# A change to a kernel

A Trainium2 kernel in raw Bass. Each change is traced through the code before it is run; then its result is given, and at the end why.

## The inputs

From the reference program:

~~~python
kernel_name = 'mk_gnn_preln_d2_gnn_r8_42a9e3'
~~~

The reference program's inputs, by name, type and shape:

~~~text
x: float32 [6250, 128]
src: int32 [106250]
dst: int32 [106250]
edge_attr_64: float32 [106250, 64]
edge_weight: float32 [106250]
L0_gnn_W: float32 [128, 128]
L0_gnn_b_lin: float32 [128]
L0_gnn_alpha: float32 [1, 4, 64]
L0_gnn_bias: float32 [128]
L1_gnn_We1: float32 [64, 128]
L1_gnn_be1: float32 [128]
L1_gnn_We2: float32 [128, 128]
L1_gnn_be2: float32 [128]
L1_gnn_Wt: float32 [1, 128]
L1_gnn_bt: float32 [128]
L1_gnn_Wn1: float32 [256, 128]
L1_gnn_bn1: float32 [128]
L1_gnn_Wn2: float32 [128, 128]
L1_gnn_bn2: float32 [128]
~~~

## The kernel

This version passes the check below. Parts that the changes do not touch are left out, as marked.

~~~python
from contextlib import ExitStack
import concourse.bass as bass
from concourse import mybir
from concourse.alu_op_type import AluOpType as ALU
P = 128
N = 6250
E = 106250
CH = 128
EC = 64
HEADS = 4
HC = CH // HEADS
SH = 2
NB = (N + P - 1) // P
NPAD = NB * P
UA = 3
UNITS_A = -(-NB // UA)
X_PARTS = [(0, 1), (1, 2), (2, 4), (4, 6), (6, 8), (8, 11), (11, 14), (14, UNITS_A)]
UB = 4
UNITS = -(-NB // UB)
TG = 4
GE = TG * P
RG = 8
HALF = RG // 2
GROUPS = -(-E // (GE * RG)) * RG
TILES = GROUPS * TG
ROUNDS = GROUPS // RG
EPAD = TILES * P
RT = RG * TG
ACCW = (N + P + P - 1) // P * P
BIG = 1.0e38
EPS = 1e-5
LCOL = 5
RW = CH + SH
FW = CH + HEADS
Q4 = P // TG
RING = 3 * RG
SPAN_SIZES = [HALF] + [RG] * (ROUNDS - 1) + [HALF]
# ... lines 38 to 43 stand in the diff
WORK = UNITS_A + RAW // UA
ZERO_PARTS = 5
LINE_TILES = [g * TG for g in range(20, SPANS[TURNS - 1][0], 14)]
LINE_STEP = 15
LINE_TILES1 = [g * TG for g in range(LINE_STEP + 7, GROUPS, LINE_STEP)]
# ... lines 49 to 53 left out
ACT_BATCH = 16
# ... lines 55 to 59 left out
BATCH = 16
ENDS = [max(0, N - max(0, E - (g + 1) * GE)) // P if g < GROUPS - 1 else NB for g in range(GROUPS)]
FIRST_END = next(g for g in range(GROUPS) if ENDS[g] > 0)
PARTS = GROUPS - FIRST_END
CUTS = [0] + ENDS[FIRST_END:]
assert all(0 < y - x <= TG for x, y in zip(CUTS, CUTS[1:]))
LAST, CLOSE = TURNS - 1, TURNS - 2
STAGES = [0, SPANS[LAST][0] - FIRST_END, PARTS]
assert STAGES == [0, 9, 13] and SPANS[CLOSE][1] == RG
PART_SLOTS = 4
GP_MIXES = range(2, STAGES[1])
ACT_ROWS = 4
ACT_STEP = P // ACT_ROWS
ACT_TILES = [g * TG for g in range(ACT_STEP + 2, GROUPS, ACT_STEP)]
assert sum(SPAN_SIZES) == GROUPS and all(z % HALF == 0 for z in SPAN_SIZES)
def gnn_layers(nc, a, out, table1, table2, table3):
    fp32, bf16, i32 = mybir.dt.float32, mybir.dt.bfloat16, mybir.dt.int32
    ACT = mybir.ActivationFunctionType
    AX = mybir.AxisListType
    ds = bass.ds
    ctx = ExitStack()
    with ctx:
# ... lines 82 to 87 stand in the diff
        upper = [ctx.enter_context(nc.psum_tensor(f"bank{n}", [P, 512], fp32)) for n in range(4, 8)]
        bank = [pair[n // 2][:, n % 2, :] for n in range(4)] + [b[:, :] for b in upper]
        both_sums = [pair[n][:, :, :] for n in range(2)]
        row_sums = [bank[0], bank[2]]
        stat_sums = [bank[1], bank[3]]
        x_rows = sb("x_rows", [P, NB, CH])
        feat = sb("feat", [P, NB, FW])
# ... lines 95 to 97 left out
        acc_w = acc2[:, 1, :]
        ident = sb("ident", [P, P])
# ... lines 100 to 105 left out
        dst_first = sb("dst_first", [1, TILES], i32)
        index = sb("index", [P, TILES], i32)
        onehot = sb("onehot", [P, 2, TG, P])
# ... lines 109 to 114 stand in the diff
            rows0 = sb("rows0", [P, RING * TG, RW], st=st)
            spare = rows0[:, GROUPS % RING * TG:RING * TG, :].rearrange("p t c -> p (t c)")
            spare_after = GROUPS - GROUPS % RING
            sums_t, top, den = (spare[:, o * NB:(o + m) * NB].rearrange("p (b c) -> p b c", b=NB) for o, m in ((0, LCOL + SH), (8, HEADS), (12, HEADS)))
            parts = spare[:, 16 * NB:24 * NB].rearrange("p (k b c) -> p k b c", k=2, b=NB)
            part = spare[:, 24 * NB:24 * NB + PART_SLOTS * TG * CH].rearrange("p (k m c) -> p k m c", k=PART_SLOTS, c=CH)
# ... lines 121 to 149 left out
            edge_w = sb("edge_w", [P, 2, RT, LCOL], st=st)
# ... lines 151 to 169 left out
            x_in = [sem(f"x_in{c}") for c in range(len(X_PARTS))]
            w_in, alpha_in, blin_in, const_set, iota_done, sel_done = (
                sem(n) for n in ("w_in", "alpha_in", "blin_in", "const_set", "iota_done", "sel_done"))
            w_t, w_tc, blin_done, wa_done, wa_copied, ba_ready = (sem(n) for n in ("w_t", "w_tc", "blin_done", "wa_done", "wa_copied", "ba_ready"))
            moments_in, mean_done, std0_done, rstd_in, norm_done, normed_in, turned, copied, projected, rows_done, logits_in, table_out = (
                sem(n) for n in ("moments_in", "mean_done", "std0_done", "rstd_in", "norm_done", "normed_in", "turned", "copied", "projected", "rows_done",
                                 "logits_in", "table_out"))
            zero_done, w2_in, raw_idx_in, own_t, own_in = (sem(n) for n in ("zero_done", "w2_in", "raw_idx_in", "own_t", "own_in"))
            def starts(w):
                return min(w * UA, NB) if w < UNITS_A else (w - UNITS_A) * UA
            def size(w):
                return (NB - (UNITS_A - 1) * UA) if w == UNITS_A - 1 else UA
# ... lines 182 to 194 left out
                return bank[4 + w % 3][:, 0:size(w) * width(w)].rearrange("p (m n) -> p m n", n=width(w))
            def converted(r):
                last = (SPANS[r][0] + SPANS[r][1]) * TG
# ... lines 198 to 203 stand in the diff
                sem(n) for n in ("pen_ready", "pen_turned", "lg_kept", "lg_turned", "seg_ready", "ends_turned", "rows_ready", "carry_turned",
                                 "delta_ready", "spread", "shift_ready", "top_ready", "w_ready", "w_turned", "ew_ready", "factor_done"))
            oh0, scaled0, agg0, acc0 = (sem(n) for n in ("oh0", "scaled0", "agg0", "acc0"))
            half_in = [sem(f"half_in{s}") for s in range(RING // HALF)]
            line_in = [sem(f"line_in{s}") for s in range(LINE_SLOTS)]
            line_index_in = sem("line_index_in")
            act_row_in = [sem(f"act_row_in{s}") for s in range(2)]
            act_index0_in = sem("act_index0_in")
            sw_t, b_chain, e_in, e_done, s_t, cb_ready, ca_ready, owned, own, sums_kept, parted, mixed, gp_mixed, count_kept, tail_in = (
                sem(n) for n in ("sw_t", "b_chain", "e_in", "e_done", "s_t", "cb_ready", "ca_ready", "owned", "own", "sums_kept", "parted", "mixed", "gp_mixed",
                                 "count_kept", "tail_in"))
            def blocks_of(u):
                return slice(CUTS[u], CUTS[u + 1])
            def spread_of(u):
                return CUTS[u + 1] - CUTS[u]
            def heads(v):
                return v.rearrange("p b (h c) -> p b h c", c=HC)
            def per_head(v, u, n):
                return v[:, blocks_of(u), 0:n].unsqueeze(3).broadcast_to([P, spread_of(u), n, HC])
            def block_rows(b, u):
                return b[:, 0:spread_of(u) * P].rearrange("p (m c) -> p m c", c=CH)
            def stage(i):
# ... lines 226 to 242 stand in the diff
                elif u < GP_MIXES.start:
                    eng.wait_ge(mixed, u + 1)
                else:
# ... lines 246 to 252 left out
            def groups(r):
                return range(SPANS[r][0], SPANS[r][0] + SPANS[r][1])
            def gathered_until(g):
                own = [n for n in range((g // HALF + 1) * HALF * TG) if n // TG % RING // HALF == g % RING // HALF and n not in LINE_TILES and n not in ACT_TILES0 and n not in EMPTY]
# ... lines 257 to 259 left out
            def row_of(n):
                if n in LINE_TILES:
                    return rows_x[:, LINE_TILES.index(n) % LINE_SLOTS, :]
                if n in ACT_TILES0:
                    return rows_w[:, ACT_TILES0.index(n) % 2, :]
# ... lines 265 to 275 left out
            def first_sync(sp):
                def load_x(c):
                    u0, u1 = X_PARTS[c]
                    b0, b1 = u0 * UA, min(u1 * UA, NB)
                    sp.dma_start(x_rows[:, b0:b1, :], a["x"][b0 * P:b1 * P, :].rearrange("(b p) c -> p b c", p=P)).then_inc(x_in[c], 16)
                def halo(r):
                    at = sum(SH * pitch(q) for q in range(r))
                    sp.dma_start(dn[0:lines(r), r % 2, :], a["dst_halo"][at:at + lines(r), :]).then_inc(dn_in[r % 2], 16)
                regs = [sp.alloc_register(f"line{q}") for q in range(BATCH)]
                def line(j):
                    if j >= LINE_SLOTS:
                        sp.wait_ge(agg0, LINE_TILES[j - LINE_SLOTS] // TG + 1)
                    for o in range(0, P, BATCH):
                        sp.load(regs, line_index[0:1, j * P + o:j * P + o + BATCH])
                        for q, v in enumerate(regs):
                            row = sp.snap(v, min_val=0, max_val=N - 1)
                            sp.dma_start(rows_x[o + q:o + q + 1, j % LINE_SLOTS, :], table1[ds(row, 1), :]).then_inc(line_in[j % LINE_SLOTS], 16)
                sp.dma_start(index[:, 0:RAW], a["src_tile"][:, 0:RAW]).then_inc(raw_idx_in, 16)
                for c in range(len(X_PARTS)):
                    load_x(c)
                sp.dma_start(index[:, RAW:], a["src_tile"][:, RAW:]).then_inc(idx_in, 16)
                sp.dma_start(dst_first[:, :], a["dst_first"]).then_inc(first_in, 16)
                sp.dma_start(dst_int[:, :], a["dst_tile"]).then_inc(dst_in, 16)
                sp.dma_start(first_all[:, :], a["dst_first"].rearrange("o t -> (o t)").partition_broadcast(P)).then_inc(dst_in, 16)
# ... lines 300 to 316 left out
                for o in range(0, E % P, BATCH):
                    fill = min(BATCH, E % P - o)
                    sp.load(regs[0:fill], line_index[0:1, len(LINE_TILES) * P + o:len(LINE_TILES) * P + o + fill])
                    for q, v in enumerate(regs[0:fill]):
                        row = sp.snap(v, min_val=0, max_val=N - 1)
                        sp.dma_start(rows0[o + q:o + q + 1, SHORT % (RING * TG), :], table1[ds(row, 1), :]).then_inc(tail_in, 16)
                sp.wait_ge(w2_in, 32)
                for u in range(PARTS):
                    wait_mixed(sp, u)
                    sp.dma_start(table3[CUTS[u] * P:CUTS[u + 1] * P, :].rearrange("(b p) c -> p b c", p=P), x_rows[:, blocks_of(u), :]).then_inc(x1_out, 16)
            def first_gpsimd(gp):
# ... lines 328 to 330 left out
                gp.memset(ident[:, :], 0.0).then_inc(sel_done, 1)
                gp.wait_ge(sel_done, 1)
                gp.affine_select(out=ident[:, :], in_=ident[:, :], compare_op=ALU.not_equal, fill=1.0, base=0,
                                 pattern=[[-1, P]], channel_multiplier=1).then_inc(sel_done, 1)
                gp.memset(eps_col[:, :], EPS).then_inc(sel_done, 1)
                gp.wait_ge(raw_idx_in, 16)
                for n in range(RAW):
                    gp.indirect_dma_start(rows0[:, n, 0:CH], None, a["x"],
                                          bass.IndirectOffsetOnAxis(index[:, n:n + 1], 0)).then_inc(half_in[n // (TG * HALF)], 16)
                gp.wait_ge(idx_in, 16)
                gp.wait_ge(table_out, 16 * UNITS_A)
                for g in range(RAW // TG, GROUPS):
                    if g >= RING:
                        gp.wait_ge(agg0, g - RING + 1)
                    for n in range(g * TG, (g + 1) * TG):
                        if n not in LINE_TILES and n not in ACT_TILES0 and n not in EMPTY:
                            gp.indirect_dma_start(rows0[:, n % (RING * TG), :], None, table1,
                                                  bass.IndirectOffsetOnAxis(index[:, n:n + 1], 0)).then_inc(half_in[g % RING // HALF], 16)
                def own_product(u):
                    mine = feat[:, blocks_of(u), 0:SH * HC]
                    gp.wait_ge(cb_ready, stage_of(u) + 1)
                    gp.tensor_tensor(heads(mine), heads(mine), per_head(own_scale, u, SH), ALU.mult).then_inc(owned, 1)
                def own_term(u):
                    gp.wait_ge(owned, u + 1)
                    gp.tensor_tensor(x_rows[:, blocks_of(u), 0:SH * HC], x_rows[:, blocks_of(u), 0:SH * HC], feat[:, blocks_of(u), 0:SH * HC],
                                     ALU.add).then_inc(own, 1)
                def mix(u):
                    gp.wait_ge(parted, u + 1)
                    gp.wait_ge(own, u + 1)
                    gp.tensor_tensor(x_rows[:, blocks_of(u), :], x_rows[:, blocks_of(u), :], part[:, u % PART_SLOTS, 0:spread_of(u)],
                                     ALU.add).then_inc(gp_mixed, 1)
# ... lines 362 to 389 left out
                own_term(10)
                mix(8)
                own_product(12)
# ... lines 393 to 399 stand in the diff
                dve.memset(select_w[:, :, :], 0.0).then_inc(set_done, 1)
                dve.memset(edge_w[:, :, :, SH:SH + 1], 1.0).then_inc(set_done, 1)
                for z in sizes:
# ... lines 403 to 412 left out
                def statistics(w):
                    for c, (u0, u1) in enumerate(X_PARTS):
                        if w == u0:
                            dve.wait_ge(x_in[c], 16)
                    if w >= UNITS_A:
                        for s in range(starts(w) // (TG * HALF), (starts(w) + size(w) - 1) // (TG * HALF) + 1):
                            dve.wait_ge(half_in[s], 16 * TG * HALF)
# ... lines 420 to 430 left out
                def evacuate(w):
# ... lines 432 to 435 left out
                    dve.tensor_tensor(given(w), product(w), bias_ext[:, 0:width(w)].unsqueeze(1).broadcast_to([P, size(w), width(w)]),
                                      ALU.add).then_inc(rows_done, 1)
                    dve.wait_ge(rows_done, w + 1)
                    dve.scalar_tensor_tensor(given(w)[:, :, CH:], given(w)[:, :, CH:], 0.2, given(w)[:, :, CH:], ALU.mult, ALU.max).then_inc(logits_in, 1)
                for s in range(WORK + 4):
                    if s < WORK:
                        statistics(s)
                    if 1 <= s <= WORK:
# ... lines 444 to 449 stand in the diff
                dve.tensor_tensor(dst_rel[:, :], dst_int[:, :], first_all[:, :], ALU.subtract).then_inc(rel_done, 1)
                dve.wait_ge(bias_in, 16)
                dve.wait_ge(set_done, 5 + 2 * SH + 3 * len(sizes))
# ... lines 453 to 478 left out
                def scan_rows(r):
# ... lines 480 to 482 left out
                    note(dve.tensor_tensor_scan(fore[0:n, :], pen_f[0:n, :], bank[4][0:n, 0:P], -BIG, ALU.add, ALU.max))
                    settle()
                    dve.tensor_tensor_scan(seg_max[0:n, ::-1], pen_b[0:n, ::-1], fore[0:n, ::-1], -BIG, ALU.add, ALU.max).then_inc(seg_ready, 1)
                def scan_row_ends(r):
# ... lines 487 to 490 left out
                    dve.tensor_tensor_scan(runs[z][:, 0, :], pens[z][:, 0, :], edge_of[z][:, 0, :], -BIG, ALU.add, ALU.max).then_inc(rows_ready, 1)
                    dve.tensor_tensor_scan(runs[z][:, 1, ::-1], pens[z][:, 1, ::-1], edge_of[z][:, 1, ::-1], -BIG, ALU.add, ALU.max).then_inc(rows_ready, 1)
# ... lines 493 to 498 left out
                def full_maxima(r):
                    n = lines(r)
                    dve.wait_ge(carry_turned, r + 1)
                    note(dve.scalar_tensor_tensor(with_prev[0:n, :], head_pen[0:n, :], bank[5][0:n, CARRY:CARRY + 1], seg_max[0:n, :], ALU.add, ALU.max))
                    settle()
                    note(dve.scalar_tensor_tensor(top0[0:n, :], tail_pen[0:n, :], bank[5][0:n, CARRY + 1:CARRY + 2], with_prev[0:n, :], ALU.add, ALU.max))
                    settle()
# ... lines 506 to 513 stand in the diff
                    note(dve.tensor_scalar(acc_w[:, ds(at[0], 1)], acc_w[:, ds(at[0], 1)], factor_w[:, 0:1], None, ALU.mult))
                    settle()
                def mask(n):
                    dve.tensor_scalar(onehot[:, n // TG % 2, n % TG, :], iota_row[:, :], dst_rel[:, n:n + 1], None, ALU.is_equal).then_inc(oh0, 1)
                def add(n, v):
                    if n:
                        dve.wait_ge(acc0, n)
                    dve.tensor_tensor(acc2[:, :, ds(v, P)], acc2[:, :, ds(v, P)], both_sums[n // TG % 2][:, :, n % TG * P:(n % TG + 1) * P],
                                      ALU.add).then_inc(acc0, 1)
                def sum_group(g, at):
                    dve.wait_ge(agg0, g + 1)
                    for t in range(TG):
                        if g + 2 < GROUPS:
                            mask((g + 2) * TG + t)
                        add(g * TG + t, at[t])
# ... lines 529 to 540 left out
                    clear(3)
                    full_maxima(r)
                    clear(4)
                    dve.memset(acc2[SH * HC:, 0, NPAD:], 0.0).then_inc(zero_done, 1)
# ... lines 545 to 566 stand in the diff
                    dve.tensor_copy(count[:, s], sums_t[:, s, SH:SH + 1].rearrange("p b o -> p (b o)")).then_inc(count_kept, 1)
                def shares(i):
                    s = stage(i)
                    m = s.stop - s.start
                    dve.wait_ge(e_done, i + 1)
                    dve.tensor_tensor(den[:, s, 0:SH], sums_t[:, s, 0:SH], sum_scale[:, s, 0:SH], ALU.mult).then_inc(b_chain, 1)
                    link(dve.tensor_tensor(den[:, s, SH:], sums_t[:, s, SH:SH + 1].broadcast_to([P, m, SH]), sum_scale[:, s, SH:], ALU.mult))
                    linked[0] += 1
                    dve.wait_ge(b_chain, linked[0])
                    link(dve.tensor_tensor(den[:, s, :], den[:, s, :], own_scale[:, s, :], ALU.add))
# ... lines 577 to 579 left out
                def scaled_sums(u):
# ... lines 581 to 583 left out
                        wait_mixed(dve, u - PART_SLOTS)
                    dve.tensor_tensor(heads(part[:, u % PART_SLOTS, 0:spread_of(u)]), heads(block_rows(sum_bank(u), u)), per_head(sum_scale, u, HEADS),
                                      ALU.mult).then_inc(parted, 1)
                def mix(u):
# ... lines 588 to 619 stand in the diff
                        keep_row_penalties(LAST)
                    if k == logits_at:
                        scan_rows(LAST)
                    if k == ends_at:
# ... lines 624 to 635 stand in the diff
                shares(0)
                sum_group(g1, at[0:TG])
                scaled_sums(0)
                sum_group(g1 + 1, at[TG:2 * TG])
                scaled_sums(1)
                mix(0)
                n = (g1 + 2) * TG
                dve.wait_ge(agg0, g1 + 3)
                add(n, at[2 * TG])
                scaled_sums(2)
                add(n + 1, at[2 * TG + 1])
                mix(1)
# ... lines 648 to 664 stand in the diff
                scaled_sums(6)
                scaled_sums(7)
                scaled_sums(8)
# ... lines 668 to 676 left out
            def first_tensor(pe):
                pe.wait_ge(w_in, 16)
                pe.wait_ge(sel_done, 3)
                pe.transpose(bank[7][:, 0:P], w0[:, :], ident[:, :]).then_inc(w_t, 1)
# ... lines 681 to 685 left out
                def turn(w):
# ... lines 687 to 689 left out
                    for j in range(size(w)):
                        last = pe.transpose(row_sums[w % 2][:, j * P:(j + 1) * P], normed[:, w % 2, j, :], ident[:, :])
                    last.then_inc(turned, 1)
                def project(w):
# ... lines 694 to 698 left out
                    for j in range(size(w)):
                        last = pe.matmul(product(w)[:, j, :], feats_t[:, w % 2, j * P:(j + 1) * P], w0_ext[:, 0:width(w)], start=True, stop=True)
                    last.then_inc(projected, 1)
# ... lines 702 to 706 left out
                def turn_own(w):
# ... lines 708 to 712 left out
                    for j in range(size(w)):
                        last = pe.transpose(row_sums[w % 2][:, j * P:(j + 1) * P], feat[:, starts(w) + j, 0:CH], ident[:, :])
                    last.then_inc(own_t, 1)
# ... lines 716 to 718 left out
                def turn_penalties(r):
                    n, step = lines(r), SH * pitch(r)
                    pe.wait_ge(pen_ready, r + 1)
                    for way in range(2):
                        last = pe.transpose(bank[5][0:1, way * step:way * step + n], row_pen[0:n, way:way + 1], ident[0:n, 0:n])
                    last.then_inc(pen_turned, 1)
                def turn_logits(r):
                    n = lines(r)
                    pe.wait_ge(lg_kept, sum(len(ring_parts(q)) for q in range(r + 1)))
                    pe.transpose(bank[4][0:n, 0:P], lg_cols[SPANS[r][1]][:, 0:n], ident[:, :]).then_inc(lg_turned, 1)
                def turn_row_ends(r):
                    n, step = lines(r), SH * pitch(r)
                    pe.wait_ge(seg_ready, r + 1)
                    for way, col in enumerate((P - 1, 0)):
                        last = pe.transpose(bank[5][0:1, (2 + way) * step:(2 + way) * step + n], seg_max[0:n, col:col + 1], ident[0:n, 0:n])
                    last.then_inc(ends_turned, 1)
                def turn_carries(r):
                    n = lines(r)
                    pe.wait_ge(rows_ready, 2 * (r + 1))
                    for way in range(2):
                        last = pe.matmul(bank[5][0:n, CARRY + way:CARRY + way + 1], runs[SPANS[r][1]][:, way, 2 * way:2 * way + n], ident[0:1, 0:1], start=True, stop=True)
                    last.then_inc(carry_turned, 1)
                def spread_delta(r):
# ... lines 742 to 745 left out
                    for h in range(SH):
                        last = pe.matmul(bank[4][:, P + 1:P + 2], select_w[:, h, :], delta[:, 1, h:h + 1], start=(h == 0), stop=(h == SH - 1))
                    last.then_inc(spread, 1)
                def turn_weights(r):
                    n, step = lines(r), SH * pitch(r)
                    pe.wait_ge(w_ready, r + 1)
                    pe.transpose(bank[5][:, WCOL:WCOL + n], weights[0:n, 0, :], ident[0:n, 0:n])
                    pe.wait_ge(top_ready, r + 1)
                    pe.transpose(bank[5][:, WCOL + step:WCOL + step + n], weights[0:n, 1, :], ident[0:n, 0:n]).then_inc(w_turned, 1)
                def sum_group(r, g):
                    k = g - SPANS[r][0]
                    if k == 0:
                        pe.wait_ge(ew_ready, 2 * (r + 1))
                    pe.wait_ge(oh0, (g + 1) * TG)
                    if g >= 2:
                        pe.wait_ge(acc0, (g - 1) * TG)
                    for t in range(TG):
                        pe.matmul(stat_sums[g % 2][t * Q4:t * Q4 + LCOL, t * P:(t + 1) * P], edge_w[:, r % 2, k * TG + t, :], onehot[:, g % 2, t, :],
                                  start=True, stop=True)
                    if k == 0:
                        spread_delta(r)
                    pe.wait_ge(scaled0, (g + 1) * TG * SH)
# ... lines 768 to 789 stand in the diff
                turn_penalties(0)
                turn_logits(0)
                turn_row_ends(0)
                turn_carries(0)
                turn_weights(0)
                for r in range(1, LAST):
                    for k, g in enumerate(groups(r - 1)):
                        sum_group(r - 1, g)
                        if k == 1:
                            turn_penalties(r)
                    turn_logits(r)
                    turn_row_ends(r)
# ... lines 802 to 807 stand in the diff
                        turn_penalties(LAST)
                    if k == logits_at:
                        turn_logits(LAST)
# ... lines 811 to 820 left out
                g1 = SPANS[LAST][0]
                sum_group(LAST, g1)
                turn_sums(0)
                turn_sums(1)
                sum_group(LAST, g1 + 1)
                turn_sums(2)
                sum_group(LAST, g1 + 2)
                turn_sums(3)
                turn_stats(9)
                sum_group(LAST, g1 + 3)
# ... lines 831 to 835 left out
            def first_scalar(act):
# ... lines 837 to 843 left out
                def root(w):
                    if w == 0:
                        act.wait_ge(sel_done, 3)
# ... lines 847 to 849 left out
                def normalize(w):
# ... lines 851 to 853 left out
                    for j in range(size(w)):
                        at = w * UA + j
                        act.activation(normed[:, w % 2, j, :], taken(w)[:, j, :], ACT.Relu, scale=rstd0[:, at:at + 1],
                                       bias=shift0[:, at:at + 1]).then_inc(normed_in, 1)
# ... lines 858 to 869 left out
                act.activation(blin_rep[:, :], ident[:, :], ACT.Identity, bias=blin_col[:, 0:1], scale=0.0).then_inc(blin_done, 1)
# ... lines 871 to 887 left out
                def keep_logits(r):
# ... lines 889 to 892 left out
                    for g in groups(r)[::HALF]:
                        act.wait_ge(half_in[g % RING // HALF], gathered_until(g))
# ... lines 895 to 911 left out
                def halo(r):
                    at = sum(SH * pitch(q) for q in range(r))
                    act.wait_ge(dn_used, r - 1)
                    act.dma_start(dn[0:lines(r), r % 2, :], a["dst_halo"][at:at + lines(r), :]).then_inc(dn_in[r % 2], 16)
# ... lines 916 to 919 left out
                def keep_weights(r):
                    step = SH * pitch(r)
                    act.wait_ge(w_turned, r + 1)
                    for kind in range(2):
                        act.copy(edge_w[:, r % 2, 0:tiles(r), kind * (SH + 1):kind * (SH + 1) + SH].rearrange("p t h -> p h t"),
                                 bank[5][:, WCOL + kind * step:WCOL + (kind + 1) * step].rearrange("p (h n) -> p h n", h=SH)[:, :, 0:tiles(r)]).then_inc(ew_ready, 1)
# ... lines 926 to 934 left out
                regs = [act.alloc_register(f"line0_{q}") for q in range(ACT_BATCH)]
# ... lines 936 to 970 left out
        with ExitStack() as st:
# ... lines 972 to 1000 left out
            b_in, cleared, moments_done, mean1, std_done1, rstd_done, norm1, hrelu1, turned1_s, relu1_s, proj1, rows1 = (
                sem(n) for n in ("b_in", "cleared", "moments_done", "mean1", "std_done1", "rstd_done", "norm1", "hrelu1", "turned1_s", "relu1_s", "proj1", "rows1"))
            tail1_in = sem("tail1_in")
            table1_out = [sem(f"table1_out{q}") for q in range(PROJ_SLOTS)]
            gathered = [sem(f"gathered{k}") for k in range(RG1)]
            w1_in, base1, oh1, h1, r1, h2, gt, efd, z1, radd, r2, agg1, acc1 = (
                sem(n) for n in ("w1_in", "base1", "oh1", "h1", "r1", "h2", "gt", "efd", "z1", "radd", "r2", "agg1", "acc1"))
            ea_in = [sem(f"ea_in{h}") for h in range(2)]
            ts_in = [sem(f"ts_in{h}") for h in range(2)]
            line1_in = [sem(f"line1_in{h}") for h in range(LINE_SLOTS)]
            line_index1_in, line_added = sem("line_index1_in"), sem("line_added")
            f_done, o_done, o_out = sem("f_done"), sem("o_done"), sem("o_out")
            act_index_in, act_in = sem("act_index_in"), [sem(f"act_in{h}") for h in range(2)]
# ... lines 1014 to 1023 left out
            def held(u):
# ... lines 1025 to 1044 left out
            def second_sync(sp):
# ... lines 1046 to 1055 left out
                def load(q):
                    e0 = q * HALF * GE
                    if q >= 2:
                        sp.wait_ge(h1, HALF * (q - 1))
                        sp.wait_ge(gt, HALF * (q - 1))
                    sp.dma_start(ea[:, q % 2, :], a["ea_t"][:, e0:e0 + HALF * GE]).then_inc(ea_in[q % 2], 16)
                    sp.dma_start(ts[:, q % 2, :], a["ts"][e0:e0 + HALF * GE].partition_broadcast(P)).then_inc(ts_in[q % 2], 16)
                regs = [sp.alloc_register(f"line1_{q}") for q in range(BATCH)]
# ... lines 1064 to 1099 left out
                for i in range(PARTS):
# ... lines 1101 to 1104 left out
                    if full < b1:
                        sp.dma_start(out[full * P:N, :], x_rows[0:N - full * P, full, :]).then_inc(o_out, 16)
                sp.wait_ge(o_out, 16 * (PARTS + 1))
            def second_gpsimd(gp):
                def gather(g, table):
                    for t in range(TG):
                        n = g * TG + t
                        if n not in LINE_TILES1 and n not in ACT_TILES and n not in EMPTY:
                            gp.indirect_dma_start(rows[:, g % RG1, t, :], None, table,
                                                  bass.IndirectOffsetOnAxis(index[:, n:n + 1], 0)).then_inc(gathered[g % RG1], 16)
                gp.wait_ge(x1_out, 16 * PARTS)
# ... lines 1116 to 1130 left out
            def second_tensor(pe):
                def turn(u):
# ... lines 1133 to 1135 left out
                    for j in range(members(u)):
                        last = pe.transpose(bank[2 + u % 2][:, j * P:(j + 1) * P], normed_of(u)[:, j, :], ident[:, :])
                    last.then_inc(turned1_s, 1)
                def project(u):
# ... lines 1140 to 1142 left out
                    for j in range(members(u)):
                        last = pe.matmul(bank[4 + u % 2][:, j * P:(j + 1) * P], turned1[:, u % 2, j * P:(j + 1) * P], wn1a[:, :], start=True, stop=True)
                    last.then_inc(proj1, 1)
# ... lines 1146 to 1152 left out
                def first_product(g):
                    if g % HALF == 0:
                        pe.wait_ge(ea_in[g // HALF % 2], 16 * (g // RG + 1))
                    if g >= 2:
                        pe.wait_ge(r1, g - 1)
                    pe.matmul(bank[g % 2][:, :], we1[:, :], ea[:, g // HALF % 2, edges(g)], start=True, stop=True).then_inc(h1, 1)
# ... lines 1159 to 1163 left out
                def third_product(g):
# ... lines 1165 to 1169 left out
                    for t in range(TG):
                        last = pe.matmul(bank[4 + g % 2][:, t * P:(t + 1) * P], ef[:, g % 2, t * P:(t + 1) * P], wn1b[:, :], start=True, stop=True)
                    last.then_inc(z1, 1)
                def aggregate(g):
# ... lines 1174 to 1179 left out
                    for t in range(TG):
                        last = pe.matmul(bank[6 + g % 2][:, t * P:(t + 1) * P], msg[:, g % 2, t, :], onehot[:, g % 2, t, :], start=True, stop=True)
                    last.then_inc(agg1, 1)
                def last_product(s):
# ... lines 1184 to 1187 left out
                    for j, b in enumerate(range(CUTS[g - FIRST_END], CUTS[g - FIRST_END + 1])):
                        last = pe.matmul(bank[6 + g % 2][:, j * P:(j + 1) * P], acc[:, b * P:(b + 1) * P], wn2[:, :], start=True, stop=True)
                    last.then_inc(f_done, 1)
                skewed(((0, first_product), (1, second_product), (2, third_product), (3, aggregate)), last_product)
                last_product(GROUPS + 3)
            def second_scalar(act):
# ... lines 1194 to 1201 left out
                def normalize(u):
# ... lines 1203 to 1205 left out
                    for j in range(members(u)):
                        at = u * UB + j
                        act.activation(normed_of(u)[:, j, :], taken1(u)[:, j, :], ACT.Relu, scale=rstd1[:, at:at + 1],
                                       bias=shift1[:, at:at + 1]).then_inc(hrelu1, 1)
# ... lines 1210 to 1216 left out
                for u in range(PARTS):
# ... lines 1218 to 1233 left out
                def time_gate(g):
                    if g % HALF == 0:
                        act.wait_ge(ts_in[g // HALF % 2], 16 * (g // RG + 1))
                    if g >= 2:
                        act.wait_ge(efd, g - 1)
                    act.activation(gate[:, g % 2], ts[:, g // HALF % 2, edges(g)], ACT.Sigmoid, bias=bt[:, 0:1], scale=wt[:, 0:1]).then_inc(gt, 1)
# ... lines 1240 to 1244 left out
                regs = [act.alloc_register(f"line2_{q}") for q in range(ACT_ROWS)]
# ... lines 1246 to 1248 left out
                def fetch(s):
# ... lines 1250 to 1254 left out
                    act.load(regs, act_index[0:1, j * P + o:j * P + o + ACT_ROWS])
                    for q, v in enumerate(regs):
                        row = act.snap(v, min_val=0, max_val=N - 1)
                        act.dma_start(rows_z[o + q:o + q + 1, j % 2, :], table2[ds(row, 1), :]).then_inc(act_in[j % 2], 16)
                skewed(((0, relu_hidden), (0, time_gate), (2, relu_message)), fetch)
            def second_vector(dve):
                def statistics(u):
                    if u < UNITS:
                        last_unit = next(i for i in range(PARTS) if CUTS[i + 1] >= upto(u + 1))
# ... lines 1264 to 1273 left out
                def scale(u):
                    dve.wait_ge(std_done1, u + 1)
                    dve.reciprocal(rstd1[:, held(u)], std1[:, held(u)]).then_inc(rstd_done, 1)
                    dve.wait_ge(rstd_done, u + 1)
                    dve.scalar_tensor_tensor(shift1[:, held(u)], mean_var[:, held(u), 0:1].rearrange("p b o -> p (b o)"), -1.0, rstd1[:, held(u)],
                                             ALU.mult, ALU.mult).then_inc(norm1, 1)
                def evacuate(u):
# ... lines 1281 to 1283 left out
                    dve.tensor_tensor(given1(u), psum_rows(bank[4 + u % 2], u), bn1_all[:, :].unsqueeze(1).broadcast_to([P, members(u), CH]),
                                      ALU.add).then_inc(rows1, 1)
                dve.wait_ge(b_in, 16 * 2)
                for s in range(WORK1 + 4):
                    if s < WORK1:
                        statistics(s)
                    if 1 <= s <= WORK1:
                        scale(s - 1)
                    if s >= 4:
# ... lines 1293 to 1299 stand in the diff
                        dve.wait_ge(agg1, g - 1)
                    for t in range(TG):
                        q = g * TG + t
                        dve.tensor_scalar(onehot[:, g % 2, t, :], iota_row[:, :], dst_rel[:, q:q + 1], None, ALU.is_equal).then_inc(oh1, 1)
                def gated(g):
# ... lines 1305 to 1308 left out
                    dve.scalar_tensor_tensor(ef[:, g % 2], bank[2 + g % 2][:, :], be2[:, 0:1], gate[:, g % 2], ALU.add, ALU.mult).then_inc(efd, 1)
                def add_sender(g):
# ... lines 1311 to 1320 left out
                    if i is not None:
                        dve.wait_ge(act_in[i % 2], 16 * P * (i // 2 + 1))
                        dve.tensor_tensor(pre[:, g % 2, 0:1], z[:, 0:1], rows_z[:, i % 2:i % 2 + 1, :], ALU.add).then_inc(line_added, 1)
                        dve.wait_ge(line_added, sum(LINE_TILES1[q] < g * TG for q in range(len(LINE_TILES1))) + i + 1)
                        dve.tensor_tensor(pre[:, g % 2, 1:TG], z[:, 1:TG], rows[:, g % RG1, 1:TG], ALU.add).then_inc(radd, 1)
                    elif j is None:
                        dve.tensor_tensor(pre[:, g % 2], z, rows[:, g % RG1], ALU.add).then_inc(radd, 1)
                    else:
                        dve.wait_ge(line1_in[j % LINE_SLOTS], 16 * P * (j // LINE_SLOTS + 1))
# ... lines 1330 to 1343 stand in the diff
                def base(s):
                    b, k = divmod(s, HALF)
                    if b < NB and k == 0:
                        dve.tensor_tensor(x_rows[:, b, :], x_rows[:, b, :], feat[:, b, 0:CH], ALU.add).then_inc(base1, 1)
                    if b < NB and k == 2:
                        dve.wait_ge(base1, 2 * b + 1)
                        dve.scalar_tensor_tensor(x_rows[:, b, :], bn2_all[:, :], count[:, b:b + 1], x_rows[:, b, :], ALU.mult, ALU.add).then_inc(base1, 1)
                def output(s):
# ... lines 1352 to 1355 left out
                    if g == FIRST_END:
                        dve.wait_ge(base1, 2 * NB)
                    i = g - FIRST_END
                    m = CUTS[i + 1] - CUTS[i]
                    dve.wait_ge(f_done, i + 1)
                    dve.tensor_tensor(x_rows[:, closed(i), :], bank[6 + g % 2][:, 0:m * P].rearrange("p (m c) -> p m c", m=m), x_rows[:, closed(i), :],
                                      ALU.add).then_inc(o_done, 1)
                skewed(((2, masks), (1, gated), (2, add_sender), (3, add)), output)
                output(GROUPS + 3)
# ... lines 1365 to 1385 left out
def kernel(**inputs):
# ... lines 1387 to 1396 left out
    dst = padded(arr("dst"), (EPAD,), N)
# ... lines 1398 to 1401 left out
    feed = {
# ... lines 1403 to 1409 left out
        "dst_first": np.ascontiguousarray(dst.reshape(TILES, P)[:, 0]).reshape(1, TILES),
# ... lines 1411 to 1420 left out
    for name, v in feed.items():
        arrays[f"in_{name}"] = v
        aps[name] = nc.dram_tensor(f"in_{name}", v.shape, mybir.dt.from_np(v.dtype), kind="ExternalInput").ap()
    fp32 = mybir.dt.float32
    out = nc.dram_tensor("out_0", (N, CH), fp32, kind="ExternalOutput").ap()
    table1 = nc.dram_tensor("table1", (NPAD, RW), fp32, kind="Internal").ap()
    table2 = nc.dram_tensor("table2", (NPAD, CH), fp32, kind="Internal").ap()
# ... lines 1428 to 1430 left out
~~~

## The check

Each version is built for the chip and then run in the instruction-level simulator with its race detector on. The run must end, and the outputs must be finite and agree with the reference within bounds. A version can fail by a data race, a semaphore race, a deadlock, NaN or inf, wrong values, a read of memory that it has not written, or a refusal by the build. The simulator fills memory that was never written with NaN and refuses most reads of bytes that still belong to an earlier tile.

## Change 1, to the kernel above

~~~diff
--- before.py
+++ after.py
@@ -38,6 +38,7 @@
 SPANS = [(sum(SPAN_SIZES[:r]), z) for r, z in enumerate(SPAN_SIZES)]
 TURNS = len(SPANS)
 RAW_TURNS = 2
+STAT_COL = 2 * P
 WCOL = 4 * SH * (RT + 2)
 CARRY = WCOL + 2 * SH * (RT + 2)
 RAW = sum(SPAN_SIZES[:RAW_TURNS]) * TG
@@ -82,6 +83,10 @@
         ctx.enter_context(nc.allow_non_contiguous_dma(reason="columns of 128 numbers"))
         def sb(name, shape, dt=fp32, st=ctx):
             return st.enter_context(nc.sbuf_tensor(name, shape, dt))
+        def first_nodes(dve, name, g):
+            regs = [dve.alloc_register(f"{name}{g * TG + q}") for q in range(HALF * TG)]
+            dve.load(regs, dst_first[0:1, g * TG:(g + HALF) * TG])
+            return [dve.snap(v, donate=True, min_val=0, max_val=N) for v in regs]
         def sem(name):
             return ctx.enter_context(nc.semaphore(name))
         pair = [ctx.enter_context(nc.psum_tensor(f"pair{n}", [P, 2, 512], fp32)) for n in range(2)]
@@ -109,6 +114,7 @@
         count = sb("count", [P, NB])
         bn2_all = sb("bn2_all", [P, CH])
         wn2 = sb("wn2", [P, CH])
+        pick = sb("pick", [P, LCOL])
         x1_out = sem("x1_out")
         first_in, idx_in, dst_in, rel_done = (sem(n) for n in ("first_in", "idx_in", "dst_in", "rel_done"))
         with ExitStack() as st:
@@ -198,6 +204,7 @@
                 return UNITS_A + -(-last // UA)
             bias_in, biased, dn_used, set_done, sc = (
                 sem(n) for n in ("bias_in", "biased", "dn_used", "set_done", "sc"))
+            pick_done = sem("pick_done")
             dn_in = [sem(f"dn_in{q}") for q in range(2)]
             (pen_ready, pen_turned, lg_kept, lg_turned, seg_ready, ends_turned, rows_ready, carry_turned, delta_ready, spread, shift_ready,
              top_ready, w_ready, w_turned, ew_ready, factor_done) = (
@@ -226,17 +233,9 @@
                 return slice(CUTS[STAGES[i]], CUTS[STAGES[i + 1]])
             def stage_of(u):
                 return next(i for i in range(2) if u < STAGES[i + 1])
-            turns_taken = ["t0", "t1", "t2", "t3", "t4", "t5", "t6", "t7", "t8", "s0", "s1", "s2", "s3", "t9", "s4", "t10", "t11", "t12",
-                           "s5", "s6", "s7", "s8", "s9", "s10", "s11", "s12"]
-            first_sums = turns_taken.index("s0")
-            turn_bank = {}
-            for name in turns_taken:
-                at = len(turn_bank)
-                turn_bank[name] = 6 + at % 2 if at < first_sums else (7, 5, 6)[(at - first_sums) % 3]
-            def stat_bank(u):
-                return bank[turn_bank[f"t{u}"]]
+            picked = bank[4][:, STAT_COL:STAT_COL + NB * LCOL].rearrange("p (b c) -> p b c", c=LCOL)
             def sum_bank(u):
-                return bank[turn_bank[f"s{u}"]]
+                return bank[(7, 6, 5)[u % 3]]
             def wait_mixed(eng, u):
                 if u in GP_MIXES:
                     eng.wait_ge(gp_mixed, u - GP_MIXES.start + 1)
@@ -393,7 +392,6 @@
                 own_term(11)
                 own_term(12)
             def first_vector(dve):
-                regs = [dve.alloc_register(f"first0_{q}") for q in range(HALF * TG)]
                 dve.memset(stat_sums[0][:, :], 0.0).then_inc(set_done, 1)
                 dve.memset(stat_sums[1][:, :], 0.0).then_inc(set_done, 1)
                 dve.memset(select[:, :, :], 0.0).then_inc(set_done, 1)
@@ -444,6 +442,8 @@
                         scale(s - 1)
                     if s >= 4:
                         evacuate(s - 4)
+                dve.wait_ge(sel_done, 3)
+                dve.tensor_reduce(pick[:, :], ident[:, :].rearrange("p (t c) -> p c t", t=TG)[:, 0:LCOL, :], AX.X, ALU.add).then_inc(pick_done, 1)
                 dve.wait_ge(iota_done, 4)
                 dve.wait_ge(first_in, 16)
                 dve.wait_ge(dst_in, 16 * 2)
@@ -506,8 +506,7 @@
                     dve.tensor_tensor(shifted[0:n, :], bank[4][0:n, 0:P], top0[0:n, :], ALU.subtract).then_inc(shift_ready, 1)
                     dve.tensor_tensor(weights[0:n, 1, :], top0[0:n, :], ends[0:n, :], ALU.mult).then_inc(top_ready, 1)
                 def first_of(g):
-                    dve.load(regs, dst_first[0:1, g * TG:(g + HALF) * TG])
-                    return [dve.snap(v, min_val=0, max_val=N) for v in regs]
+                    return first_nodes(dve, "first0_", g)
                 def rescale(r, at):
                     dve.wait_ge(factor_done, 2 * (r + 1))
                     note(dve.tensor_scalar(acc[:, ds(at[0], 1)], acc[:, ds(at[0], 1)], factor[:, 0:1], None, ALU.mult))
@@ -545,22 +544,20 @@
                 for n in range(2 * TG):
                     mask(n)
                 maxima(0)
-                at = first_of(0)
+                at = {0: first_of(0), HALF: first_of(HALF)}
                 dve.wait_ge(zero_done, 2 * ZERO_PARTS + 1)
                 dve.wait_ge(own_in, UNITS_A)
-                rescale(0, at)
+                rescale(0, at[0])
                 linked = [0]
                 def link(ins):
                     linked[0] += 1
                     ins.then_inc(b_chain, 1)
                     dve.wait_ge(b_chain, linked[0])
-                def gather_stats(u):
-                    dve.wait_ge(sw_t, u + 1)
-                    dve.tensor_reduce(sums_t[:, blocks_of(u), 0:LCOL], block_rows(stat_bank(u), u).rearrange("p b (t c) -> p b c t", t=TG)[:, :, 0:LCOL, :],
-                                      AX.X, ALU.add).then_inc(sums_kept, 1)
                 def maxima_of(i):
                     s = stage(i)
-                    dve.wait_ge(sums_kept, STAGES[i + 1])
+                    dve.wait_ge(sw_t, STAGES[i + 1])
+                    dve.tensor_copy(sums_t[:, s, 0:LCOL], picked[:, s, :]).then_inc(sums_kept, 1)
+                    dve.wait_ge(sums_kept, i + 1)
                     link(dve.tensor_tensor(top[:, s, :], sums_t[:, s, SH + 1:], logit[:, s, :], ALU.max))
                     dve.tensor_tensor(parts[:, 0, s, :], sums_t[:, s, SH + 1:], top[:, s, :], ALU.subtract).then_inc(e_in, 1)
                     dve.tensor_tensor(parts[:, 1, s, :], logit[:, s, :], top[:, s, :], ALU.subtract).then_inc(e_in, 1)
@@ -588,32 +585,31 @@
                     dve.wait_ge(parted, u + 1)
                     dve.wait_ge(own, u + 1)
                     dve.tensor_tensor(x_rows[:, blocks_of(u), :], x_rows[:, blocks_of(u), :], part[:, u % PART_SLOTS, 0:spread_of(u)], ALU.add).then_inc(mixed, 1)
+                def sum_half(k, g):
+                    if k % HALF == 1 and g + 2 * HALF - 1 < GROUPS:
+                        at[g + 2 * HALF - 1] = first_of(g + 2 * HALF - 1)
+                    sum_group(g, at[g - k % HALF][k % HALF * TG:(k % HALF + 1) * TG])
                 for r in range(1, LAST):
                     span = groups(r - 1)
                     for k, g in enumerate(span):
-                        if k and k % HALF == 0:
-                            at = first_of(g)
-                        sum_group(g, at[k % HALF * TG:(k % HALF + 1) * TG])
+                        sum_half(k, g)
                         if g < NB:
                             dve.tensor_tensor(x_rows[:, g, :], x_rows[:, g, :], bias_all[:, :], ALU.add).then_inc(biased, 1)
                         if k == 0:
                             penalties(r)
                         if k == 2:
                             keep_row_penalties(r)
-                    at = first_of(groups(r)[0])
                     scan_rows(r)
                     scan_row_ends(r)
                     full_maxima(r)
                     dve.wait_ge(acc0, (span[-1] + 1) * TG)
-                    rescale(r, at)
+                    rescale(r, at[groups(r)[0]])
                 dve.wait_ge(biased, NB)
                 dve.wait_ge(agg0, spare_after)
                 link(dve.tensor_copy(sums_t[:, :, LCOL:], logit[:, :, SH:]))
                 logits_at, ends_at, carries_at, _ = parts_after(LAST)
                 for k, g in enumerate(groups(CLOSE)):
-                    if k == HALF:
-                        at = first_of(g)
-                    sum_group(g, at[k % HALF * TG:(k % HALF + 1) * TG])
+                    sum_half(k, g)
                     if k == 0:
                         penalties(LAST)
                     if k == 2:
@@ -624,12 +620,8 @@
                         scan_row_ends(LAST)
                     if k == carries_at:
                         full_maxima(LAST)
-                    if k >= 1:
-                        gather_stats(k - 1)
                 g1 = SPANS[LAST][0]
-                at = first_of(g1)
-                gather_stats(7)
-                gather_stats(8)
+                at = at[g1]
                 maxima_of(0)
                 dve.wait_ge(acc0, g1 * TG)
                 rescale(LAST, at)
@@ -648,17 +640,13 @@
                 add(n + 2, at[2 * TG + 2])
                 scaled_sums(3)
                 add(n + 3, at[2 * TG + 3])
-                gather_stats(9)
                 n = (g1 + 3) * TG
                 dve.wait_ge(agg0, g1 + 4)
                 add(n, at[3 * TG])
                 scaled_sums(4)
                 add(n + 1, at[3 * TG + 1])
-                gather_stats(10)
                 add(n + 2, at[3 * TG + 2])
-                gather_stats(11)
                 add(n + 3, at[3 * TG + 3])
-                gather_stats(12)
                 maxima_of(1)
                 scaled_sums(5)
                 shares(1)
@@ -768,22 +756,14 @@
                     for t in range(TG):
                         last = pe.matmul(row_sums[g % 2][:, t * P:(t + 1) * P], row_of(g * TG + t)[:, 0:CH], onehot[:, g % 2, t, :], start=True, stop=True)
                     last.then_inc(agg0, 1)
-                def before_turn(name):
-                    held = [m for m in turns_taken[:turns_taken.index(name)] if turn_bank[m] == turn_bank[name]]
-                    if held:
-                        kind, u = held[-1][0], int(held[-1][1:])
-                        if kind == "t":
-                            pe.wait_ge(sums_kept, u + 1)
-                        else:
-                            pe.wait_ge(parted, u + 1)
                 def turn_stats(u):
-                    before_turn(f"t{u}")
                     pe.wait_ge(acc0, (FIRST_END + u + 1) * TG)
-                    for j, b in enumerate(range(CUTS[u], CUTS[u + 1])):
-                        last = pe.transpose(stat_bank(u)[:, j * P:(j + 1) * P], acc_w[:, b * P:(b + 1) * P], ident[:, :])
+                    for b in range(CUTS[u], CUTS[u + 1]):
+                        last = pe.matmul(picked[:, b, :], acc_w[:, b * P:(b + 1) * P], pick[:, :], start=True, stop=True)
                     last.then_inc(sw_t, 1)
                 def turn_sums(u):
-                    before_turn(f"s{u}")
+                    if u >= 3:
+                        pe.wait_ge(parted, u - 2)
                     for j, b in enumerate(range(CUTS[u], CUTS[u + 1])):
                         last = pe.transpose(sum_bank(u)[:, j * P:(j + 1) * P], acc[:, b * P:(b + 1) * P], ident[:, :])
                     last.then_inc(s_t, 1)
@@ -802,6 +782,7 @@
                     turn_carries(r)
                     turn_weights(r)
                 logits_at, ends_at, carries_at, weights_at = parts_after(LAST)
+                pe.wait_ge(pick_done, 1)
                 for k, g in enumerate(groups(CLOSE)):
                     sum_group(CLOSE, g)
                     if k == 1:
@@ -1293,7 +1274,7 @@
                         evacuate(s - 4)
                 dve.wait_ge(x1_out, 16 * PARTS)
                 dve.wait_ge(cleared, PARTS + 1)
-                regs = [dve.alloc_register(f"first1_{q}") for q in range(HALF * TG)]
+                at = {0: first_nodes(dve, "first1_", 0)}
                 dve.wait_ge(w1_in, 16 * 7)
                 def masks(g):
                     if g >= 2:
@@ -1330,14 +1311,12 @@
                         dve.tensor_tensor(pre[:, g % 2, 0:1], z[:, 0:1], rows_y[:, j % LINE_SLOTS:j % LINE_SLOTS + 1, :], ALU.add).then_inc(line_added, 1)
                         dve.wait_ge(line_added, j + sum(n < g * TG for n in ACT_TILES) + 1)
                         dve.tensor_tensor(pre[:, g % 2, 1:TG], z[:, 1:TG], rows[:, g % RG1, 1:TG], ALU.add).then_inc(radd, 1)
-                at = [None]
                 def add(g):
-                    if g % HALF == 0:
-                        dve.load(regs, dst_first[0:1, g * TG:(g + HALF) * TG])
-                        at[0] = [dve.snap(r, min_val=0, max_val=N) for r in regs]
+                    if g % HALF == 1 and g + HALF - 1 < GROUPS:
+                        at[g + HALF - 1] = first_nodes(dve, "first1_", g + HALF - 1)
                     dve.wait_ge(agg1, g + 1)
                     for t in range(TG):
-                        v = at[0][g % HALF * TG + t]
+                        v = at[g - g % HALF][g % HALF * TG + t]
                         if g or t:
                             dve.wait_ge(acc1, g * TG + t)
                         dve.tensor_tensor(acc[:, ds(v, P)], acc[:, ds(v, P)], bank[6 + g % 2][:, t * P:(t + 1) * P], ALU.add).then_inc(acc1, 1)
~~~

### Trace

1. The hunks, in order.
- `STAT_COL = 2 * P` = 256, a column offset in `bank[4]`.
- `first_nodes`: allocates `HALF * TG` = 16 new VectorE registers per call, loads `dst_first`, snaps with `donate=True`.
- `pick` [128, 5] fp32 in SBUF; semaphore `pick_done`.
- `turns_taken`, `turn_bank`, `stat_bank` go; `picked` = `bank[4][:, 256:501]` as [128, 49, 5]; `sum_bank(u)` = banks 7, 6, 5 by `u % 3`.
- The shared `regs` of `first_vector` go.
- VectorE builds `pick` from `ident` after `sel_done >= 3`, increments `pick_done`.
- `first_of` calls `first_nodes`; `at` becomes a dict, seeded with groups 0 and 4.
- `gather_stats` goes; `maxima_of(i)` waits `sw_t`, copies `picked` to `sums_t`, counts `sums_kept` per stage.
- `sum_half` prefetches registers two halves ahead; used in the main loop and the CLOSE loop; `at = at[g1]`.
- `before_turn` goes; `turn_stats` becomes matmuls into `picked`; `turn_sums` waits `parted >= u - 2`.
- TensorE waits `pick_done` before the CLOSE loop.
- `second_vector`: `at` dict, prefetch one half ahead.

2. Constants. NB = 49, GE = 512, GROUPS = 26·8 = 208, TILES = 832, ROUNDS = 26, TURNS = 27. SPANS: span 0 is (0, 4), span r is (4 + 8(r−1), 8), LAST = 26 is (204, 4), CLOSE = 25 is (196, 8). STAGES[1] = 9 = 204 − FIRST_END gives FIRST_END = 195 and PARTS = 13, matching the assert.

3. `pick`. `ident` viewed as "p c t" with t = 4, c = 32; the sum over t gives pick[p, c] = 1 when p % 32 = c, for c < 5. The matmul gives picked[m, b, c] = Σ_t acc_w[32t + c, b·128 + m], the same sum that `gather_stats` formed after the transpose. Rows with zero weight come from `stat_sums`, zeroed by memset, added into `acc_w`, so 0·x is finite provided `acc_w` was cleared on all partitions; the `clear` lines are left out, but `add` reads all 128 partitions of `acc2`. `ident` is complete at `sel_done >= 2`; 3 covers it. TensorE reads `pick` only after `pick_done >= 1`. Values agree.

4. Placement. 256 + 245 = 501 ≤ 512, inside one bank, clear of columns 0:128 (logits) and 128:130 (`spread_delta`). Each matmul has `start=True, stop=True`; the Trainium skill, "PSUM — Partial Sum Buffer", says such a matmul clears written-bits, not data, so earlier blocks of `picked` survive. The two-step group in `spread_delta` is issued back to back and matmuls run in program order, so no `turn_stats` matmul splits it. That page also warns that two engines on one bank × quadrant at once collide even on disjoint columns; steps 7 and 8 test this.

5. Register keys, first phase. Span 0: g = 1, k = 1 loads at[8]. Span 1 (4..11): g = 5 loads at[12], g = 9 loads at[16]; it reads at[4], at[8]. Span r starting at s loads s + 8 and s + 12. `rescale(1, at[4])` is seeded; `rescale(2, at[12])` was loaded at g = 5. Span 24 (188) loads 196, 200. CLOSE: g = 197 loads at[204]; g = 201 gives 208, not < 208, skipped. `at[g1]` = at[204] exists. The largest slice is 816:832 of 832. Second phase: g = 1 loads at[4], ..., g = 201 loads at[204]; g = 205 gives 208, skipped. `first_in` was waited on by VectorE before either. Every key resolves.

6. Register count. Each phase makes 52 calls of 16 allocations; up to three sets (48) are live in the first phase, two in the second, if donated registers are released after last use. Does VectorE hold that many? The Trainium skill does not say; left open.

7. Stage 0 on bank 4. TensorE writes `turn_stats(0..8)` in lines left out (811 to 820), during and after CLOSE. The removed `gather_stats(k - 1)` at `k >= 1` places `turn_stats(u)` near trip u + 1; it waits `acc0 >= (196 + u)·4`. VectorE reads bank 4 in `scan_rows(LAST)` at `logits_at` and in `full_maxima(LAST)` (`shifted` from `bank[4][0:n, 0:P]`) at `carries_at`. Take `turn_stats(u)` at trip k: VectorE's `sum_group(g + 1)` waits `agg0 >= g + 2`, so anything TensorE issued before that group's row matmuls is done; a `turn_stats` issued after TensorE's `sum_group(g)` and after `turn_logits(LAST)` may overlap VectorE's scan on trip k, unless `turn_row_ends` (waits `seg_ready`) stands before it. `parts_after` and the order in those lines are not printed, so this exposure stays undecided. ScalarE's reader behind `factor_done` is also unprinted.

8. Stage 1 on bank 4, from printed lines. VectorE: `maxima_of(0)` waits `sw_t >= 9`, copies `picked[:, 0:CUTS[9], :]`, waits `sums_kept >= 1`, then `rescale(LAST)`, `shares(0)`, `sum_group(g1)`. TensorE `sum_group(LAST, 204)` at k = 0 runs `spread_delta(26)`, writing bank 4 column 129. Its waits: `ew_ready >= 54` (ScalarE), `oh0 >= 205·4`, `acc0 >= 203·4`, and inside `spread_delta` lines 742 to 745, left out, evidently on `delta_ready`. `oh0 >= 820` is met by masks for group 204, issued in VectorE's `sum_group(202)`; `acc0 >= 812` by adds of group 202. Both precede `maxima_of(0)` on VectorE. In the other direction, the copy waits only `sw_t >= 9`, incremented by `turn_stats(8)`, which needs `acc0 >= (195 + 9)·4` = 816, the end of group 203. If `turn_stats(8)` stands before line `g1 = ...` on TensorE (it is absent from the printed tail, which goes on to `turn_stats(9)`), then `spread_delta(26)` follows it. So `sw_t` reaches 9 and at once releases both VectorE's copy from bank 4, all partitions, and TensorE's stat matmuls and `spread_delta` write to bank 4, all partitions. VectorE's `rescale(LAST)` waits `factor_done >= 54`, which depends on the spread, but that wait comes after the copy. No printed wait on `sums_kept` remains on TensorE, since `before_turn` was its only user. The printed VectorE lines between the CLOSE loop and `maxima_of(0)` are none, so `delta_ready` for round 26 is raised before the copy and cannot order it. The pair is unordered: TensorE write against VectorE read, same bank × quadrant, disjoint columns. The reader that produces `factor` from the spread columns is likewise unordered with the copy if it is ScalarE. In the earlier version the stats lived in banks 6 and 7, so this overlap is new.

9. `turn_stats(9)` waits `acc0 >= 820`, raised by adds after the copy was confirmed by `sums_kept >= 1`; ordered. `maxima_of(1)` waits `sw_t >= 13`, and `sums_kept` reaches 2 as waited.

10. `turn_sums`. Before: s0 → 7, s1 → 5, s2 → 6; now 7, 6, 5. Reuse at u ≥ 3 waits `parted >= u - 2`, the read of u − 3 in the same bank. Bank 5 is first written at u = 2, after `sum_group(LAST, 204)` waited `ew_ready >= 54`, covering ScalarE's copies; VectorE's carry reads precede `w_ready`. Banks 6 and 7 no longer hold stats. Deadlock check: `turn_sums(3)` needs `scaled_sums(0)`, which follows adds of group 204 and needs `s_t >= 1`; the matmuls of group 204 and `turn_sums(0)` are both issued earlier on TensorE. No cycle.

11. Weighing. Values, keys and counts hold. The register budget of step 6 would be met first, at build, but rests on nothing printed. The unordered bank 4 pair of step 8 follows from printed waits and exists on every schedule; step 7 may add an earlier one of the same kind. The doubt is whether the detector flags disjoint columns of one bank. The forecast is a PSUM bank conflict reported as a data race.

Verdict before the run: it fails with a data race (chance of passing: 33 in 100).

### Result

The version failed with a data race.

~~~text
PsumBankConflict: PSUM bank conflict (core 0): DVE READ(bank4) and the earlier PE WRITE(bank4) both use PSUM bank 4, partitions 0-31, and nothing orders them: the earlier instruction is PE instruction #2197 and engine DVE is only synchronized with PE instructions through #2193.
Prior Instruction I-48941 :  PE Matmult out=[dt.float32@bank4_set+301:[[512, 128], [1, 5]]] in=[dt.float32@pick_set:[[5, 128], [1, 5]], dt.float32@acc2_set+7552:[[12800, 128], [1, 128]]] start_tensor_calc=True stop_tensor_calc=True tile_size=(128, 128) tile_position=(0, 0)  update:S[sw_t]++1
Current Instruction I-61063 : DVE TensorScalarPtr wait:S[lg_turned]>=27 out=[dt.float32@fore_set:[[128, 34], [1, 128]]] in=[dt.float32@pen_f_set:[[128, 34], [1, 128]], -100000000000000000000000000000000000000, dt.float32@bank4_set:[[512, 34], [1, 128]]] op0=AluOpType.add reverse0=False op1=AluOpType.max reverse1=False apply_transpose=False is_tensor_scalar_addr=False is_scalar_tensor_tensor=True is_tensor_tensor_scan=True negate_second_output=False  update:S[sc]++1
~~~

## Trying a fix

Step 7 exposed this pair: PE #2197 writes block 9 of `picked` (256 + 45 = column 301 of bank 4), while the scan of `scan_rows(LAST)` reads bank 4 behind `lg_turned >= 27`. Statistics need their own bank: bank 6, leaving `sum_bank` banks 7 and 5; this also removes step 8's overlap.

~~~diff
--- before.py
+++ after.py
@@ -234,7 +234,7 @@
             def stage_of(u):
                 return next(i for i in range(2) if u < STAGES[i + 1])
-            picked = bank[4][:, STAT_COL:STAT_COL + NB * LCOL].rearrange("p (b c) -> p b c", c=LCOL)
+            picked = bank[6][:, STAT_COL:STAT_COL + NB * LCOL].rearrange("p (b c) -> p b c", c=LCOL)
             def sum_bank(u):
-                return bank[(7, 6, 5)[u % 3]]
+                return bank[(7, 5)[u % 2]]
             def wait_mixed(eng, u):
                 if u in GP_MIXES:
@@ -763,6 +763,6 @@
                     last.then_inc(sw_t, 1)
                 def turn_sums(u):
-                    if u >= 3:
-                        pe.wait_ge(parted, u - 2)
+                    if u >= 2:
+                        pe.wait_ge(parted, u - 1)
                     for j, b in enumerate(range(CUTS[u], CUTS[u + 1])):
                         last = pe.transpose(sum_bank(u)[:, j * P:(j + 1) * P], acc[:, b * P:(b + 1) * P], ident[:, :])
~~~

Bank 6 then holds only `picked` in the closing part; `turn_stats(9)` waits for `acc0 >= 820`, after the first copy. Bank 5 is taken at `turn_sums(1)`, behind `ew_ready >= 54`, where the passing kernel took it too. The tighter wait is met: `turn_sums(2)` needs only `scaled_sums(0)`, whose inputs precede it on TensorE. The remaining risks are the left-out tail of TensorE and the second phase, which the failed run did not reach; they weigh moderately. Chance of passing: 84 in 100.

The patched version passed the check.

The run confirms that `picked` in bank 6 and sums in banks 7 and 5 pass; the patched version was not run on a chip. It cures the fault by keeping the statistics out of the bank that the scan reads. It gives up the third sum bank, so `turn_sums` from part 2 on waits for one `parted` count more. No run reported step 8's pair, so its removal shows only in the code. The offset `STAT_COL` is left over.

## Why change 1 failed

The rule that decides the case comes from the Trainium skill, "PSUM — Partial Sum Buffer": two engines on one bank × quadrant at once collide even on disjoint columns. So the free columns 256:501 of bank 4 gave the statistics no protection.

Before the change, parts 0 to 8 went to banks 6 and 7, away from the logits. A chip would be harmed when write and read overlap: status 1004 and possibly wrong reads.

The trace in hindsight. The reported pair is step 7's, left "undecided" because the TensorE order in CLOSE was left out; the verdict rested on another pair, step 8's copy against `spread_delta(26)`. That pair rests on unprinted waits and a guess about `delta_ready`, so step 11 goes too far in saying that it "follows from printed waits"; no run reported it, and it is absent from the patched version, where `picked` is in bank 6. Step 8 also has `sw_t` release TensorE, and names its stat matmuls beside `spread_delta` as writers of bank 4: no printed TensorE wait reads `sw_t`, and the matmuls of `sum_group` that use `edge_w` write `stat_sums`, banks 1 and 3. Its claim that the stats lived in banks 6 and 7 holds only in part: `turn_bank` put `t9` and `t11` in bank 5. Step 11's doubt is settled: disjoint columns are flagged. Step 6's is settled: the build accepted the registers, and the patched version keeps them. Recounts 501, 820, 812, 816, 54 and 52 hold.

To carry over. When a change moves a TensorE output into spare columns of a PSUM bank already in use, list every access to that bank by another engine that may run beside the new writes or beside the new reads of that output, and find a semaphore that orders each pair; disjoint columns in the same quadrant do not separate them.
